# Order of the opening steps (first encoder groups and second-block transposes) in the static schedule of a two-layer GNN kernel

A Trainium2 kernel in raw Bass, reviewed for correctness before it was run.

## The reference

~~~python
import numpy as np
import jax
import jax.numpy as jnp
def _softmax(x, axis=-1):
    return jax.nn.softmax(x, axis=axis)
def _gelu(x):
    return jax.nn.gelu(x, approximate=True)
def _silu(x):
    return jax.nn.silu(x)
def _sigmoid(x):
    return jax.nn.sigmoid(x)
def _layernorm(x, axis=-1, eps=1e-05):
    m = jnp.mean(x, axis=axis, keepdims=True)
    v = jnp.var(x, axis=axis, keepdims=True)
    return (x - m) / jnp.sqrt(v + eps)
def _scatter_add(tgt, idx, src, axis=0):
    return tgt.at[idx].add(src)
def _segment_sum(src, seg, n):
    return jax.ops.segment_sum(src, seg, n)
kernel_name = 'mk_gnn_preln_d2_gnn_r8_d3d61d'
def setup_inputs(seed: int=0):
    np.random.seed(seed)
    _w = jnp.asarray
    def _rec_inputs():
        import jax
        import jax.numpy as jnp
        _gk = jax.random.key(seed)
        x = 0.5 + 0.2886 * jax.random.normal(jax.random.fold_in(_gk, 1), (1250, 1024), jnp.float32)
        src = jax.random.randint(jax.random.fold_in(_gk, 2), (20000,), 0, 1250, jnp.int32)
        dst = jax.random.randint(jax.random.fold_in(_gk, 3), (20000,), 0, 1250, jnp.int32)
        _o = jnp.argsort(dst, stable=True)
        src = src[_o]
        dst = dst[_o]
        edge_weight = jax.random.uniform(jax.random.fold_in(_gk, 12), (20000,), jnp.float32, 0.0, 0.999998)
        return (x, src, dst, edge_weight)
    x, src, dst, edge_weight = _rec_inputs()
    def _L0_gnn_setup():
        import jax, jax.numpy as jnp
        import numpy as np
        N_NODES = 6250
        N_EDGES = 100000
        IN_SIZE = 1024
        EMB = 500
        key = jax.random.key(seed)
        ks = jax.random.split(key, 9)
        x = jax.random.uniform(ks[0], (N_NODES, IN_SIZE), dtype=jnp.float32)
        edge_index = jax.random.randint(ks[1], (2, N_EDGES), 0, N_NODES, dtype=jnp.int32)
        edge_weight = jax.random.uniform(ks[2], (N_EDGES,), dtype=jnp.float32)
        s = 0.05
        wenc = jax.random.normal(ks[3], (EMB, IN_SIZE), dtype=jnp.float32) * s
        benc = jax.random.normal(ks[4], (EMB,), dtype=jnp.float32) * s
        wdec = jax.random.normal(ks[5], (IN_SIZE, EMB), dtype=jnp.float32) * s
        bdec = jax.random.normal(ks[6], (IN_SIZE,), dtype=jnp.float32) * s
        conv_weight = jax.random.normal(ks[7], (EMB, EMB), dtype=jnp.float32) * 0.1
        lin_weight = jax.random.normal(ks[8], (EMB, EMB), dtype=jnp.float32) * 0.1 + jnp.eye(EMB, dtype=jnp.float32)
        return {'x': x, 'edge_index': edge_index, 'edge_weight': edge_weight, 'wenc': wenc, 'benc': benc, 'wdec': wdec, 'bdec': bdec, 'conv_weight': conv_weight, 'lin_weight': lin_weight}
    _L0_gnn_all = _L0_gnn_setup()
    _L0_gnn_in = {k: v for k, v in _L0_gnn_all.items() if k in ('wenc', 'benc', 'wdec', 'bdec', 'conv_weight', 'lin_weight')}
    del _L0_gnn_all
    def _L1_gnn_setup():
        import jax, jax.numpy as jnp
        import numpy as np
        N = 2500
        E = 40000
        D_IN = 1024
        D_OUT = 1024
        key = jax.random.key(seed)
        k1, k2, k3, k4 = jax.random.split(key, 4)
        x = jax.random.normal(k1, (N, D_IN), dtype=jnp.float32)
        edge_index = jax.random.randint(k2, (2, E), 0, N, dtype=jnp.int64)
        W = jax.random.normal(k3, (D_OUT, D_IN), dtype=jnp.float32) * (1.0 / np.sqrt(D_IN))
        b = jax.random.normal(k4, (D_OUT,), dtype=jnp.float32) * 0.01
        return {'x': x, 'edge_index': edge_index, 'W': W, 'b': b}
    _L1_gnn_all = _L1_gnn_setup()
    _L1_gnn_in = {k: v for k, v in _L1_gnn_all.items() if k in ('W', 'b')}
    del _L1_gnn_all
    return {'x': x, 'src': src, 'dst': dst, 'edge_weight': edge_weight, 'L0_gnn_wenc': _L0_gnn_in['wenc'], 'L0_gnn_benc': _L0_gnn_in['benc'], 'L0_gnn_wdec': _L0_gnn_in['wdec'], 'L0_gnn_bdec': _L0_gnn_in['bdec'], 'L0_gnn_conv_weight': _L0_gnn_in['conv_weight'], 'L0_gnn_lin_weight': _L0_gnn_in['lin_weight'], 'L1_gnn_W': _L1_gnn_in['W'], 'L1_gnn_b': _L1_gnn_in['b']}
def reference(x, src, dst, edge_weight, L0_gnn_wenc, L0_gnn_benc, L0_gnn_wdec, L0_gnn_bdec, L0_gnn_conv_weight, L0_gnn_lin_weight, L1_gnn_W, L1_gnn_b):
    import jax
    import jax.numpy as jnp
    def _L0_gnn_ref(x, edge_index, edge_weight, wenc, benc, wdec, bdec, conv_weight, lin_weight):
        import jax, jax.numpy as jnp
        import numpy as np
        N_NODES = 6250
        N_EDGES = 100000
        IN_SIZE = 1024
        EMB = 500
        h = jax.nn.sigmoid(x @ wenc.T + benc)
        h2 = h @ conv_weight
        src, dst = (edge_index[0], edge_index[1])
        msgs = h2[src] * edge_weight[:, None]
        agg = jax.ops.segment_sum(msgs, dst, num_segments=x.shape[0])
        hout = agg + h @ lin_weight.T
        p = hout @ wdec.T + bdec
        return p
    def _L1_gnn_ref(x, edge_index, W, b):
        import jax, jax.numpy as jnp
        import numpy as np
        N = 2500
        E = 40000
        D_IN = 1024
        D_OUT = 1024
        num_nodes = x.shape[0]
        self_idx = jnp.arange(num_nodes, dtype=edge_index.dtype)
        ei = jnp.concatenate([edge_index, jnp.stack([self_idx, self_idx], axis=0)], axis=1)
        row, col = (ei[0], ei[1])
        h = jnp.einsum('nd,od->no', x, W) + b
        deg = jnp.zeros((num_nodes,), dtype=h.dtype).at[row].add(1.0)
        deg_inv_sqrt = deg ** (-0.5)
        norm = deg_inv_sqrt[row] * deg_inv_sqrt[col]
        msg = norm[:, None] * h[col]
        out = jax.ops.segment_sum(msg, row, num_segments=num_nodes)
        return out
    edge_index = jnp.stack([src, dst])
    h = jnp.maximum(_layernorm(x, axis=-1), 0.0)
    x = x + _L0_gnn_ref(h, edge_index, edge_weight, L0_gnn_wenc, L0_gnn_benc, L0_gnn_wdec, L0_gnn_bdec, L0_gnn_conv_weight, L0_gnn_lin_weight)
    h = jnp.maximum(_layernorm(x, axis=-1), 0.0)
    x = x + _L1_gnn_ref(h, edge_index, L1_gnn_W, L1_gnn_b)
    return x
_drawn_inputs = setup_inputs
def setup_inputs(seed=0):
    import zlib
    import numpy as np
    out = dict(_drawn_inputs(seed))
    spreads = {}
    factors = {'L0_gnn_benc': 2.943, 'L0_gnn_bdec': 8.0, 'L1_gnn_b': 64.0}
    for name, (base, spread) in spreads.items():
        noise = np.random.default_rng([zlib.crc32(name.encode()), seed]).standard_normal(out[name].shape)
        drawn = base * np.exp(spread * noise) if base else spread * noise
        out[name] = jnp.asarray(drawn.astype(out[name].dtype))
    for name, factor in factors.items():
        out[name] = (out[name] * factor).astype(out[name].dtype)
    return out
~~~

## The kernel before

This version failed with a data race:

~~~text
PsumBankConflict: PSUM bank conflict (core 0): Activation READ(bank5) and the earlier PE WRITE(bank5) both use PSUM bank 5, partitions 0-31, and nothing orders them: the earlier instruction is PE instruction #88 and engine Activation is only synchronized with PE instructions through #84. Two engines may not access one 2048-byte PSUM bank within the same 32-partition quadrant at the same time, reads included and whether or not their bytes overlap (here partitions 0-127 on PE and 0-127 on Activation): the bank is one single-ported RAM per partition and the hardware does not arbitrate. On trn2 the NEFF runs to completion and NRT reports TRAINIUM_NC_ERROR_TYPE_PSUM_COLLISION (NRT_EXEC_COMPLETED_WITH_ERR, code 1004), a colliding read can return corrupted data and a colliding Activation or DVE write is mostly dropped; measured for every pairing of a PE write, an Activation read or write and a DVE read or write in one block, clean across quadrants and across banks. Order the two with a semaphore wait, or put them on different banks. (neuron-cc's scheduler fences such pairs, in a pass concourse does not run; Tile serializes the accesses to each PSUM bank.)
Prior Instruction I-3317 :  PE Matmult out=[dt.float32@bank5_set+384:[[512, 128], [1, 128]]] in=[dt.float32@ident_56_set:[[128, 128], [1, 128]], dt.float32@h0_3_101_set+128:[[1024, 128], [1, 128]]] start_tensor_calc=True stop_tensor_calc=True is_transpose=True tile_size=(128, 128) tile_position=(0, 0)  update:S[acc_ready]++1
[cut]
~~~

Parts that the change does not touch are left out, as marked.

~~~python
from contextlib import ExitStack
import concourse.bass as bass
from concourse import mybir
ALU = mybir.AluOpType
ACT = mybir.ActivationFunctionType
AX = mybir.AxisListType.X
F32 = mybir.dt.float32
F32R = mybir.dt.float32r
F16 = mybir.dt.float16
BF16 = mybir.dt.bfloat16
I32 = mybir.dt.int32
U32 = mybir.dt.uint32
NODES, D, F, EDGES = 1250, 1024, 500, 20000
P = 128
T = 10
KD = D // P
KF = 4
FP = KF * P
B = 2 * P
NB = 5
S = 500
NS = 3
W = 25
NW = NODES // W
WS = S // W
WC = W * T
SUB = 5
SD = W // SUB
KC = SD * T
ROWS = NODES // SD
EP = 125
RG = ROWS // EP
ALIGN = 16
ROW = 128
HC = EDGES // ALIGN // EP
CH = EDGES // EP
RING = 3
UNITS = 4
STG = 4
XBANKS = 6
LATE = 2
XRING = 6
WPARTS = 3
LAG = 2
SIGS = 4
FIRST = 6
AHEAD = 2
OPEN = 4.0
PAIR = 2
HSCALE = 1024.0
MAGIC = 12582912.0
EPS = 1e-5
KEY, SLO, W1, W2, W3 = range(5)
NODESP = P * T
HK = KD // 2
LEFTS = 4
ZCOLS = 2 * P * NB
PRODUCTS = (
    ((0, 1), 0, (0, 0)),
    ((0, 0), 1, (0, 0)),
    ((0, 0), 1, (1, 0)),
    ((1, 0), 1, (1, 1)),
    ((0, 1), 1, (0, 1)),
    ((0, 0), 2, (1, 1)),
    ((1, 1), 2, (1, 0)),
)
NP = len(PRODUCTS)
FINAL = {out: p for p, (_, _, out) in enumerate(PRODUCTS)}
CHAIN = {p: max([q for q in range(p) if PRODUCTS[q][1] == PRODUCTS[p][1]], default=None) for p in range(NP)}
LEFT_SUMS = {2: ((0, 0), (1, 0), (0, 0)), 4: ((0, 1), (0, 1), (0, 0)), 5: ((0, 0), (1, 1), (0, 0))}
RIGHTS = (
    (3, (0, 1), (0, 0)),
    (2, (1, 1), "before"),
    (6, (1, 0), "before"),
    (5, (1, 1), (0, 1)),
    (4, (1, 1), None),
    (0, (1, 0), None),
    (1, (0, 0), None),
)
NK = len(RIGHTS) - 2
RIGHT_AT = ((1, 2), (1, 13), (13, 14), (24, 24), (None, 25), (None, 34), (None, 36))
TRADES = ((0, 2), (1, None), (2, 3), (None, 4), (3, None), (4, 5), (None, 6))
def tile_rows(t):
    return min(P, NODES - P * t)
def feat_rows(f):
    return min(P, F - P * f)
def block_cols(b):
    return min(B, NODES - B * b)
def agg_cols(n):
    return min(S, NODES - S * n)
def schedule():
    def turn(b):
        return [("t", b, q) for q in range(KD // 2)]
    def statistics(b):
        return [("stats", 2 * b), ("stats", 2 * b + 1), ("var", 2 * b, 2 * b + 2), ("scale", 2 * b, 2 * b + 2)]
    def norms(b):
        return [("norm", 2 * b), ("norm", 2 * b + 1)]
    def encoder(b):
        return [("e", b, f) for f in range(KF)]
    def mix(*lists):
        return [s for _, _, s in sorted(((j + 0.5) / len(l), i, s) for i, l in enumerate(lists) for j, s in enumerate(l))]
    cut_we = [("cut", "we", k) for k in range(KD)]
    cut_wc = [("cut", "wc", k) for k in range(KF)]
    cut_wl = [("cut", "wl", k) for k in range(KF)]
    opening = [("swl", 0, f) for f in range(KF)]
    def lo(*groups):
        return [("lo", *g) for g in groups]
    t0, t1, e = turn(0), turn(1), encoder(0)
    first, second, third = statistics(0), statistics(1), statistics(2)
    steps = [("idents",)] + first + [("starts",), second[0], norms(0)[0], second[1], norms(0)[1]] + cut_we[:3]
    steps += t0[:2] + lo(t0[0]) + [second[2], t0[2]] + lo(t0[1]) + [t0[3]] + lo(t0[2]) + cut_we[3:6] + [second[3], cut_we[6]]
    steps += lo(t0[3]) + [cut_we[7]] + norms(1)
    steps += [third[0], e[0], t1[0], e[1], ("parts",), third[1], t1[1], third[2]] + t1[2:] + lo(e[0]) + norms(2)[:1] + lo(t1[0])
    steps += [third[3]] + lo(e[1]) + [e[2], ("fields",)] + lo(e[2], t1[1], t1[2]) + [e[3]] + lo(t1[3]) + norms(2)[1:]
    dense = [("edges",)]
    for b in range(1, NB):
        eb = encoder(b)
        dense += eb[:1] + (turn(b + 1) if b + 1 < NB else [])
        if b == NB - 2:
            dense += [("load", "wc")]
        if b + 2 < NB:
            dense += mix(eb[1:], statistics(b + 2) + norms(b + 2))
        elif b + 1 < NB:
            dense += eb[1:]
        else:
            dense += eb[1:2] + mix(eb[2:], cut_wc)
    dense += [("load", "wl")] + [("g", t) for t in range(4)] + mix(cut_wl, [("g", t) for t in range(4, T)]) + opening[:2]
    def due(w):
        return w + OPEN * (NW - w) / NW
    stream = [(0, ("hot", 0)), (0, ("hot", 1))]
    for w in range(NW):
        stream += [(due(w), ("win", w))]
        if w == WS + STG:
            stream += [(due(w), ("raw", 0))]
        if w + 2 < NW:
            stream += [(due(w), ("hot", w + 2))]
    begin = dense.index(("edges",)) + 1
    total, spent, late = sum(s[0] in ("e", "g", "swl") for s in dense[begin:]), 0, [e[3]]
    for i, s in enumerate(dense + [("end",)]):
        while stream and i >= begin and (stream[0][0] * total <= spent * NW or s[0] == "end"):
            if stream[0][1] == ("hot", 0):
                steps += [("lo", *g) for g in late]
                late = []
            steps += [stream.pop(0)[1]]
            if len(late) > LAG:
                steps += [("lo", *late.pop(0))]
        if s[0] != "end":
            steps += [s]
            if i >= begin:
                spent += s[0] in ("e", "g", "swl")
        if s[0] in ("e", "g", "t", "edges"):
            late += [s]
        if len(late) > LAG:
            steps += [("lo", *late.pop(0))]
    steps += [("lo", *g) for g in late]
    steps += [("general",)]
    sums = list(range(T))
    for n in range(NS):
        if n:
            steps += [("swl", n, f) for f in range(KF)]
        units = [("unit", n, k) for k in range(T)]
        steps += units[:AHEAD] + (opening[2:] if n == 0 else [])
        for k in range(T):
            steps += units[k + AHEAD:k + AHEAD + 1]
            steps += [("sk", n, k)]
            if n == 0:
                steps += [("degree", k)] + ([("flip", k)] if k < T - 2 else [])
            if (n, k) == (1, 0):
                steps += [("degrees",), ("row",), ("flip", T - 2), ("flip", T - 1)]
            if n == 1 and k > 2:
                steps += [("rowsum", sums.pop(0)) for _ in range(1 if k in (4, 6) else 2) if sums]
            if n == NS - 1 and k % 2 and k > 1:
                steps += [("cut", "wd", k // 2 - 1)]
        if n + 1 < NS:
            steps += [("raw", n + 1)] + ([("load", "wd")] if n == 1 else [])
        steps += [("s", n)]
    for t in range(T):
        steps += [("p", t), ("stats1", t), ("roots1", t), ("norm1", t)]
        if t:
            steps += [("h1lo", t - 1)]
    steps += [("h1lo", T - 1), ("load", "w1")]
    steps += [("layer1",), ("bias",)]
    shares = [("share", t) for t in range(T)]
    products = [(p, b) for p in range(NP) for b in range(NB)]
    for b in range(NB):
        for f in range(KD):
            steps += [("z", b, f)]
            if b < 3 and f % 2:
                steps += shares[:1]
                shares = shares[1:]
            here = KD * b + f
            for i, (_, _, minus) in enumerate(RIGHTS):
                if minus and RIGHT_AT[i][0] == here:
                    steps += [("mix", i, k) for k in range(HK)]
            for i in range(len(RIGHTS)):
                if RIGHT_AT[i][1] == here:
                    steps += [("right", i, k) for k in range(HK)]
        steps += [("fold", b)]
        if b >= NB - LEFTS + 1:
            steps += [("left", *products[b - NB + LEFTS - 1])]
    steps += [("trade",)]
    for i, (p, b) in enumerate(products):
        steps += [("sum", *s) for s in products[i + LEFTS:i + LEFTS + 1] if s[0] in LEFT_SUMS]
        steps += [("left", *s) for s in products[i + LEFTS - 1:i + LEFTS]]
        steps += [("o", p, b)]
        if b == NB - 1 and p + 2 < NP:
            steps += [("fetch", p + 2)]
    return steps
def build(nc, x, edge_rows, heads_dst, nat_src, nat_dst, nat_w,
          wenc, benc, wdec, wconv, wlin, w1, b1, out):
    adj = nc.dram_tensor("adj_scratch", (P, NW, WC), F32).ap()
    rest = nc.dram_tensor("rest_scratch", (P, T, NODES), F16).ap()
    row = nc.dram_tensor("row_scratch", (T, P), F32).ap()
    kept = nc.dram_tensor("right_scratch", (NK, P, 2, HK, D // 2), F32).ap()
    STEPS = schedule()
    banks_of, before_in_bank, accs, frees, his, last, turns = {}, {}, {}, {}, {}, {}, {}
    def bank_for(g, first, n):
        i = turns.get((first, n), 0)
        turns[first, n] = i + 1
        banks_of[g] = first + i % n
        before_in_bank[g] = last.get(banks_of[g])
        last[banks_of[g]] = g
    dense = (0, XBANKS)
    for s in STEPS:
        if s[0] == "p":
            dense = (0, 8)
        if s[0] == "swl":
            bank_for(("s", s[1], s[2]), *dense)
        elif s[0] in ("t", "e", "g", "z", "edges"):
            bank_for(s, *dense)
        elif s[0] == "o":
            if CHAIN[s[1]] is None:
                bank_for(s, *dense)
            else:
                banks_of[s] = banks_of["o", CHAIN[s[1]], s[2]]
                last[banks_of[s]] = s
        elif s[0] == "p":
            for i in range(2):
                bank_for((*s, i), *dense)
        if s[0] in ("t", "e", "g", "z", "s", "p", "o", "edges"):
            parts = {"s": KF, "p": 2}.get(s[0])
            for g in [s] if parts is None else [(*s, i) for i in range(parts)]:
                accs[g] = len(accs)
                if s[0] != "z":
                    frees[g] = len(frees)
                if s[0] in ("t", "g", "s"):
                    his[g] = len(his)
    nth = {(p, b): p * NB + b for p in range(NP) for b in range(NB)}
    sums = {s: i + 1 for i, s in enumerate([s for s in STEPS if s[0] in ("fold", "sum")])}
    mixes = {s[1:]: i + 1 for i, s in enumerate([s for s in STEPS if s[0] == "mix"])}
    made = {p: i for i, (p, _, _) in enumerate(RIGHTS)}
    cuts = {s: i for i, s in enumerate([s for s in STEPS if s[0] == "cut"])}
    with ExitStack() as ctx:
        base = (nc.sbuf_base + 31) // 32 * 32
        def at(name, shape, dt, off):
            n = 1
            for s in shape[1:]:
                n *= s
            assert base + off + n * (2 if dt in (F16, BF16) else 4) <= nc.sbuf_usable_end, name
            return nc.alloc_sbuf_tensor_at(name, shape, dt, offset=base + off)
        def sem(name):
            return ctx.enter_context(nc.semaphore(name))
        top = [0]
        def small(name, shape, dt):
            n = 1
            for s in shape[1:]:
                n *= s
            off = top[0]
            top[0] += (n * (2 if dt in (F16, BF16) else 4) + 31) // 32 * 32
            return at(name, shape, dt, off)
        kkey = small("kkey", [128, ROWS, 2], BF16)
        skey = small("skey", [128, ROWS, 2], BF16)
        wq = small("wq", [128, ROWS, WPARTS, 2], BF16)
        iota_s = small("iota_s", [128, 128], BF16)
        a2_rest = at("a2_rest", [P, T, B], F16, 0)
        dis_row = at("dis_row", [P, NODESP], F32, 0)
        assert top[0] >= T * B * 2
        iota_k = small("iota_k", [128, WC], BF16)
        ident = small("ident", [128, 128], F32)
        ident16 = small("ident16", [128, 128], F16)
        identb = small("identb", [128, 128], BF16)
        lane = small("lane", [128, 128], F32)
        pcol = small("pcol", [128, 1], F32)
        ones = small("ones", [128, 2], F32)
        half16 = small("half16", [128, 1], F16)
        benc_c = small("benc_c", [P, KF], F32)
        stats = small("stats", [P, 2, 2, 6], F32)
        mv = small("mv", [P, T, 2], F32)
        std = small("std", [P, T], F32)
        rstd = small("rstd", [P, T], F32)
        nbias = small("nbias", [P, T], F32)
        deg = small("deg", [P, T], F32)
        dsq = small("dsq", [P, T], F32)
        dis = small("dis", [P, T], F32)
        dis_s = small("dis_s", [P, T], F32)
        dis_u = small("dis_u", [P, T], F32)
        dis16 = small("dis16", [P, T, 2], F16)
        csum = small("csum", [P, T], F32)
        cb = small("cb", [P, T], F32)
        minus_half = small("minus_half", [P, 2], F32)
        epsc = small("epsc", [P, 1], F32)
        wbase = small("wbase", [EP, RG], F32)
        start_f = small("start_f", [EP, RG], F32)
        start = small("start", [EP, RG], U32)
        cap = small("cap", [EP, 1], F32)
        missed = small("missed", [1, 1], I32)
        dacc = small("dacc", [P, WC], F32)
        R_HT = (top[0] + 31) // 32 * 32
        R_C = R_HT + 40000
        R_H0T = R_HT + 4 * KD * ZCOLS + 4 * 8192 + 1024
        R_STG = R_H0T + 32768
        R_RAW = R_STG + 4000 + SIGS * B * 4
        R_G = R_RAW + 20000
        R_OX = R_G + 40960
        R_X = R_OX + (RING * SUB * (256 + 8 * KC) + 31) // 32 * 32
        R_END = R_X + 4 * 4096
# ... lines 317 to 370 left out
        bank = [ctx.enter_context(nc.psum_tensor(f"bank{i}", [128, 512], F32)) for i in range(8)]
# ... lines 372 to 470 left out
        def cut_lo(eng, ops, s):
            raw_w, parts = cut_of[s[1]]
            eng.wait_ge(cut_hi, cuts[s] + 1)
            ops.tensor_tensor(parts[1][:, s[2], :], raw_w[:, s[2], :], parts[0][:, s[2], :].bitcast(F32),
                              ALU.subtract).then_inc(cut_ready[s[1]], 1)
        def loaded(eng, name, k):
            eng.wait_ge(we_in[k * 2 // KD] if name == "we" else cut_in[name], 16)
        def side(b, place):
            t, h = place
            return zs[:, HK * h:HK * (h + 1), P * (2 * b + t):P * (2 * b + t + 1)]
        def slot_of(i):
            return (i + 1) % 2
        def left_free(eng, p, b):
            i = nth[p, b] - LEFTS
# ... lines 485 to 487 left out
        def _(sp):
            def rows(a, t):
                return a[P * t:P * t + tile_rows(t), :]
            def load_raw(n, done):
                sp.dma_start(raw[:, 0:agg_cols(n) // W, :, :].rearrange("p w s d -> p w (s d)"),
# ... lines 493 to 500 left out
            for s in STEPS:
# ... lines 502 to 529 left out
                elif s[:2] == ("load", "w1"):
                    def fourth(h):
                        return w1[512 * h[0]:512 * (h[0] + 1), 512 * h[1]:512 * (h[1] + 1)].rearrange("(k p) f -> p k f", p=P)
                    def bring(i):
                        _, first, minus = RIGHTS[i]
# ... lines 535 to 608 left out
        def _(pool):
# ... lines 610 to 624 left out
            for s in STEPS:
# ... lines 626 to 634 left out
                elif s[0] == "var":
                    t0, t1 = s[1:]
                    pool.wait_ge(var_ready, t0 // 2 + 1)
                    nc.gpsimd.tensor_tensor(std[:, t0:t1], dis[:, t0:t1], minus_half[:, 0:t1 - t0], ALU.pow).then_inc(power_ready, 1)
                elif s[0] == "general":
                    pool.wait_ge(missed_ready, 1)
# ... lines 641 to 669 left out
        def _(act):
# ... lines 671 to 679 left out
            for s in STEPS:
# ... lines 681 to 694 left out
                elif s[0] == "cut":
                    raw_w, parts = cut_of[s[1]]
                    loaded(act, s[1], s[2])
                    nc.scalar.copy(parts[0][:, s[2], :], raw_w[:, s[2], :]).then_inc(cut_hi, 1)
                elif s[0] == "t":
                    b, q = s[1:]
# ... lines 701 to 719 left out
                elif s[0] == "g":
# ... lines 721 to 723 left out
                    nc.scalar.copy(g_[0][0:n, t, :], bank[banks_of[s]][0:n, 0:F]).then_inc(hi_ready, 1)
                elif s[0] == "parts":
                    act.wait_ge(rows_in, 16 * RG)
                    sf, df, a = [e[:] for e in er[0:3]]
# ... lines 728 to 829 left out
        def _(dve):
# ... lines 831 to 857 left out
            for s in STEPS:
# ... lines 859 to 871 left out
                elif s[0] == "var":
                    t0, t1 = s[1:]
                    dve.wait_ge(iotas, 11)
                    dve.wait_ge(mv_ready, t1)
                    v.tensor_scalar(dis[:, t0:t1], mv[:, t0:t1, 1], EPS, None, ALU.add).then_inc(var_ready, 1)
                elif s[0] == "scale":
                    t0, t1 = s[1:]
                    y, q, var = std[:, t0:t1], dsq[:, t0:t1], dis[:, t0:t1]
                    dve.wait_ge(power_ready, t0 // 2 + 1)
                    link(v.scalar_tensor_tensor(q, y, -0.5, y, ALU.mult, ALU.mult))
                    link(v.tensor_tensor(q, q, var, ALU.mult))
                    link(v.scalar_tensor_tensor(rstd[:, t0:t1], q, 1.5, y, ALU.add, ALU.mult))
                    v.scalar_tensor_tensor(nbias[:, t0:t1], mv[:, t0:t1, 0], -1.0, rstd[:, t0:t1], ALU.mult, ALU.mult).then_inc(rstd_ready, 1)
                elif s[0] == "cut":
                    cut_lo(dve, v, s)
                elif s[0] == "fields":
# ... lines 888 to 901 left out
                    v.scalar_tensor_tensor(f[KEY], a, 1.0, sf, ALU.add, ALU.mult).then_inc(fields_ready, 1)
                elif s == ("lo", "edges"):
                    s = s[1:]
                    acc_done(dve, s)
# ... lines 906 to 908 left out
                elif s[0] == "hot":
# ... lines 910 to 923 left out
                    v.tensor_tensor(o_key[:, r, :, 1:, :].rearrange("p w n (c i) -> p w n c i", i=2), key.unsqueeze(2).broadcast_to(shape),
                                    wq[:, ws, :, :].unsqueeze(3).broadcast_to(shape), ALU.mult).then_inc(pair_ready, 1)
                elif s[:2] == ("lo", "t"):
                    s = s[1:]
                    b, q = s[1:]
                    n = block_cols(b)
                    hi_done(dve, s)
                    v.tensor_tensor(h0T[b % 2][1][:, 2 * q:2 * q + 2, 0:n],
                                    bank[banks_of[s]][:, 0:2 * B].rearrange("p (k n) -> p k n", k=2)[:, :, 0:n],
                                    h0T[b % 2][0][:, 2 * q:2 * q + 2, 0:n].bitcast(F32), ALU.subtract).then_inc(bank_free, 1)
                elif s[:2] == ("lo", "e"):
                    b, f = s[2:]
                    m, n = feat_rows(f), block_cols(b)
                    dve.wait_ge(sig_ready, b * KF + f + 1)
                    v.tensor_tensor(hT[1][0:m, f, B * b:B * b + n], sig[0:m, (b * KF + f) % SIGS, 0:n],
                                    hT[0][0:m, f, B * b:B * b + n].bitcast(F32), ALU.subtract).then_inc(bank_free, 1)
                elif s[:2] == ("lo", "g"):
                    s = s[1:]
                    t = s[1]
# ... lines 943 to 1149 left out
        def _(pe):
            def take(g):
                if before_in_bank[g] is not None:
                    read_done(pe, before_in_bank[g])
                elif banks_of[g] >= XBANKS:
                    pe.wait_ge(stage_ready, NW)
                return bank[banks_of[g]]
            def product(o, lhs, rhs, first, last):
                pe.matmul(o, lhs[0], rhs[0], start=first, stop=False, skip_group_check=True)
                pe.matmul(o, lhs[0], rhs[1], start=False, stop=False, skip_group_check=True)
                return pe.matmul(o, lhs[1], rhs[0], start=False, stop=last, skip_group_check=True)
            def layer1_z(o, b, f, tiles, parts):
                c = block_cols(b)
                for k in tiles:
                    n = tile_rows(k)
                    pe.wait_ge(h1_ready, k + 1)
                    pe.wait_ge(flipped, 16 * T)
                    for part in parts:
                        if part:
                            pe.wait_ge(rest_again, 16 * (b + 1))
                        moving = a2_rest[0:n, k, 0:c] if part else a2[0:n, k, B * b:B * b + c]
                        for i in range(2):
                            ins = pe.matmul(o, h1[i][0:n, k, 128 * f:128 * (f + 1)], moving,
                                            start=(k == 0 and part == 0 and i == 0),
                                            stop=(k == T - 1 and part == parts[-1] and i == 1),
                                            skip_group_check=True)
                return ins
            def layer1(parts):
                for s in STEPS[STEPS.index(("layer1",)) + 1:]:
                    if s[0] == "bias":
                        if len(parts) > 1:
                            o = bank[0]
                            read_done(pe, ("p", T - 1, 1))
# ... lines 1183 to 1194 left out
                    elif s[0] == "z":
                        b, f = s[1:]
                        c = block_cols(b)
                        if b == 0 and f < FIRST:
                            if f == 0:
                                banks = []
                                for i in range(FIRST):
                                    banks += [take(("z", 0, i))]
                                    layer1_z(banks[i][:, 0:c], 0, i, range(T - LATE), parts)
                            ins = layer1_z(banks[f][:, 0:c], 0, f, range(T - LATE, T), parts)
                        else:
                            ins = layer1_z(take(s)[:, 0:c], b, f, range(T), parts)
                        ins.then_inc(acc_ready, 1)
                    elif s[0] == "o":
# ... lines 1209 to 1372 left out
def kernel(**inputs):
# ... lines 1374 to 1377 left out
    def rows(v, pad):
        v = np.concatenate([v, np.full(ROW + ALIGN, pad, v.dtype)]).view(np.int32)
        return np.lib.stride_tricks.sliding_window_view(v, ROW)[0:EDGES + ALIGN:ALIGN]
    def natural(v):
        return np.ascontiguousarray(v.reshape(EP, CH))
    def padded(v):
        return np.ascontiguousarray(np.concatenate([v, np.zeros((FP - len(v), *v.shape[1:]), v.dtype)]))
    arrays = {
        "x": a["x"],
# ... lines 1387 to 1396 left out
    args = [nc.dram_tensor(n, v.shape, mybir.dt.from_np(v.dtype), kind="ExternalInput").ap() for n, v in arrays.items()]
    out = nc.dram_tensor("out", (NODES, D), F32, kind="ExternalOutput").ap()
    build(nc, *args, out)
    r = run_bass_kernel_spmd(nc, [arrays], core_ids=[0])
    return r.results[0]["out"]
~~~

## The change

The change reorders the opening of the static schedule so that the first two encoder groups of block 0 stand next to each other, ahead of the first transpose group of block 1. `accs`, and the ring of six dense PSUM banks, are numbered from `STEPS`. With the new order the `acc_ready` value ScalarE waits for should match the order in which TensorE finishes its groups, which removes the bank 5 conflict. The helper `lo` is also defined a little earlier, with no change in what it does.

~~~diff
--- before.py
+++ after.py
@@ -96,22 +96,22 @@
     def norms(b):
         return [("norm", 2 * b), ("norm", 2 * b + 1)]
     def encoder(b):
         return [("e", b, f) for f in range(KF)]
+    def lo(*groups):
+        return [("lo", *g) for g in groups]
     def mix(*lists):
         return [s for _, _, s in sorted(((j + 0.5) / len(l), i, s) for i, l in enumerate(lists) for j, s in enumerate(l))]
     cut_we = [("cut", "we", k) for k in range(KD)]
     cut_wc = [("cut", "wc", k) for k in range(KF)]
     cut_wl = [("cut", "wl", k) for k in range(KF)]
     opening = [("swl", 0, f) for f in range(KF)]
-    def lo(*groups):
-        return [("lo", *g) for g in groups]
     t0, t1, e = turn(0), turn(1), encoder(0)
     first, second, third = statistics(0), statistics(1), statistics(2)
     steps = [("idents",)] + first + [("starts",), second[0], norms(0)[0], second[1], norms(0)[1]] + cut_we[:3]
     steps += t0[:2] + lo(t0[0]) + [second[2], t0[2]] + lo(t0[1]) + [t0[3]] + lo(t0[2]) + cut_we[3:6] + [second[3], cut_we[6]]
     steps += lo(t0[3]) + [cut_we[7]] + norms(1)
-    steps += [third[0], e[0], t1[0], e[1], ("parts",), third[1], t1[1], third[2]] + t1[2:] + lo(e[0]) + norms(2)[:1] + lo(t1[0])
+    steps += [third[0], e[0], e[1], t1[0], ("parts",), third[1], t1[1], third[2]] + t1[2:] + lo(e[0]) + norms(2)[:1] + lo(t1[0])
     steps += [third[3]] + lo(e[1]) + [e[2], ("fields",)] + lo(e[2], t1[1], t1[2]) + [e[3]] + lo(t1[3]) + norms(2)[1:]
     dense = [("edges",)]
     for b in range(1, NB):
         eb = encoder(b)
~~~

## The check

The check is the build for the chip, then a run in the instruction-level simulator with its race detector on. The run must end, and the outputs must be finite and agree with the reference within bounds. The ways it can end:

A. it passes
B. a data race: two accesses to the same memory (SBUF, PSUM or DRAM) that nothing orders, a PSUM bank conflict among them
C. a semaphore race: a wait that different increments can meet, or an increment or clear that is not ordered with a wait and can change what the wait sees
D. deadlock or hang: instructions wait on each other for ever, whether the build finds the cycle, the simulator stops, or the run times out
E. NaN or inf turns up in an output or on the way
F. wrong values: finite, but they differ from the reference by more than the check allows
G. a read of memory that was never written or still holds another tile's data, or an access out of bounds
H. the build refuses the kernel: no space, an operand or instruction that the hardware rules do not allow, or a check of the builder such as low-precision accumulation
I. the chip stops the program with an error

## The review, before the run

**The earlier fault.** ScalarE read bank 5 (`t(1,0)`) while ordered only after PE #84; the transposes of that group end at #88. In the old order `accs` numbered e0=4, t(1,0)=5, e1=6. The report fits a PE that finishes e0 and e1 as a pair (`PAIR = 2`) before that transpose, so the sixth `acc_ready` belonged to e1. The PE body is not shown, so this is an inference. Now e0=4, e1=5, t(1,0)=6, which agrees with such a PE. This fault looks closed.

**Banks now.**
- t(0,0..3) take 0-3, e0 4, e1 5, t(1,0..3) 0-3, e2 4, e3 5, edges 0, e(1,0) 1.
- The pair e0/e1 meets two fresh banks, so neither waits for a reader.

**`bank_free`: the doubtful place.** `frees[g] = len(frees)` numbers groups in the order of the main steps. The opening increments come from VectorE's `("lo", ...)` steps, each ending in `.then_inc(bank_free, 1)`, in the order those stand in `STEPS`. Waits by count need the two orders to agree.
- `frees`: t(0,0..3)=0-3, e0=4, e1=5, t(1,0)=6, t(1,1)=7, t(1,2)=8, t(1,3)=9, e2=10, e3=11.
- `lo` order: t(0,0..3)=0-3, e0=4, t(1,0)=5, e1=6, e2=7, t(1,1)=8, t(1,2)=9, t(1,3)=10, e3=11.

The second order comes from `lo(e[0]) + norms(2)[:1] + lo(t1[0])`, then `lo(e[1])`, `lo(e[2], t1[1], t1[2])` and `lo(t1[3])`. The change swaps e1 and t(1,0) in `frees` but leaves the `lo` steps alone. The displacement of e2 was there before the change.

`read_done` is hidden. The natural body waits for `bank_free >= frees[g] + 1`, and no visible table counts `lo` steps. Taken so:
- e2 over e0 in bank 4: waits 5, and the fifth increment is e0. Safe.
- e3 over e1 in bank 5: waits 6, which is the `lo` of t(1,0), not of e1. That `lo` follows ScalarE's high copy of t(1,0), which follows its sigmoid read of e1. The bank is still safe.
- edges over t(1,0) in bank 0: waits 7, and t(1,0) is sixth. Safe.
- e(1,0) over t(1,1) in bank 1: waits 8. The eighth increment is the `lo` of e2; t(1,1) is ninth. VectorE's read of `bank[banks_of[s]]` for t(1,1) is not ordered before PE's write by this wait.

The operands of e(1,0) have the same trouble. The low half of `h0T[1]` is announced only through `bank_free`. A wait for t(1,3) asks for 10, while its `lo` is the eleventh increment. Even if PE waited for all four transposes before its first matmul, the last chunk would be read without order.

Nothing visible closes this. `("fields",)` runs on VectorE before these `lo` steps. `hot` is followed on PE only at `win`, which is due after several encoder groups. Likely timing may put VectorE first, but the detector judges order by semaphores. The Trainium skill's PSUM page says two engines in the same bank and quadrant collide even when both only read.

**Found safe.**
- `late = [e[3]]` and the FIFO after it keep `lo` and `frees` in the same order from e3 on.
- `his` counts only t, g and s groups, whose relative order is unchanged; `sig_ready` uses `b * KF + f + 1`, and e0..e3 keep their order.
- `sig` has four slots; slot 1 is reused by e(1,1), long after the `lo` of e1.
- No cycle: the `lo` of e2 needs ScalarE e2, then PE e2, which needs only the fifth increment.
- All shown `bank_free` increments come from VectorE in order, so no semaphore race shows.
- Moving `lo` above `mix` only moves a definition. Shapes, dtypes, space and arithmetic are untouched.

**Least trust:** `lo(e[2], t1[1], t1[2])` against `frees[g] = len(frees)`. The version passes only if hidden code counts `lo` steps on its own.

A 0.24, B 0.64, C 0.02, D 0.04, E 0.01, F 0.02, G 0.02, H 0.01, I 0.00

Forecast: B

## The result

The version failed with a data race.

~~~text
PsumBankConflict: PSUM bank conflict (core 0): PE WRITE(bank1) and the earlier DVE READ(bank1) both use PSUM bank 1, partitions 0-31, and nothing orders them: the earlier instruction is DVE instruction #66 and engine PE is only synchronized with DVE instructions through #65. Two engines may not access one 2048-byte PSUM bank within the same 32-partition quadrant at the same time, reads included and whether or not their bytes overlap (here partitions 0-127 on DVE and 0-127 on PE): the bank is one single-ported RAM per partition and the hardware does not arbitrate. On trn2 the NEFF runs to completion and NRT reports TRAINIUM_NC_ERROR_TYPE_PSUM_COLLISION (NRT_EXEC_COMPLETED_WITH_ERR, code 1004), a colliding read can return corrupted data and a colliding Activation or DVE write is mostly dropped; measured for every pairing of a PE write, an Activation read or write and a DVE read or write in one block, clean across quadrants and across banks. Order the two with a semaphore wait, or put them on different banks. (neuron-cc's scheduler fences such pairs, in a pass concourse does not run; Tile serializes the accesses to each PSUM bank.)
Prior Instruction I-1803 : DVE TensorTensor wait:S[hi_ready]>=6 out=[dt.float32r@h0T11_91_set+512:[[2048, 128], [1, 512]]] in=[dt.float32@bank1_set:[[512, 128], [1, 512]], dt.float32@h0T10_90_set+512:[[2048, 128], [1, 512]]] op=AluOpType.subtract  update:S[bank_free]++1
Current Instruction I-3438 :  PE Matmult wait:S[we_ready]>=1 out=[dt.float32@bank1_set:[[512, 128], [1, 256]]] in=[dt.float32r@h0T10_90_set:[[2048, 128], [1, 256]], dt.float32r@we0_96_set:[[4000, 128], [1, 128]]] start_tensor_calc=True stop_tensor_calc=False tile_size=(128, 128) tile_position=(0, 0) 
~~~

## The repair

A later version passed the same check. Against the failing version:

~~~diff
--- before.py
+++ after.py
@@ -235,22 +235,24 @@
                 banks_of[s] = banks_of["o", CHAIN[s[1]], s[2]]
                 last[banks_of[s]] = s
         elif s[0] == "p":
             for i in range(2):
                 bank_for((*s, i), *dense)
         if s[0] in ("t", "e", "g", "z", "s", "p", "o", "edges"):
             parts = {"s": KF, "p": 2}.get(s[0])
             for g in [s] if parts is None else [(*s, i) for i in range(parts)]:
                 accs[g] = len(accs)
-                if s[0] != "z":
+                if s[0] in ("s", "p", "o"):
                     frees[g] = len(frees)
                 if s[0] in ("t", "g", "s"):
                     his[g] = len(his)
+        elif s[0] == "lo":
+            frees[s[1:]] = len(frees)
     nth = {(p, b): p * NB + b for p in range(NP) for b in range(NB)}
     sums = {s: i + 1 for i, s in enumerate([s for s in STEPS if s[0] in ("fold", "sum")])}
     mixes = {s[1:]: i + 1 for i, s in enumerate([s for s in STEPS if s[0] == "mix"])}
     made = {p: i for i, (p, _, _) in enumerate(RIGHTS)}
     cuts = {s: i for i, s in enumerate([s for s in STEPS if s[0] == "cut"])}
     with ExitStack() as ctx:
         base = (nc.sbuf_base + 31) // 32 * 32
         def at(name, shape, dt, off):
             n = 1
~~~

## Which parts matter

Each of these was run through the same check:

- only the part of the repair at lines 248 to 248 (from `nth = {(p, b): p * NB + b for p in range(NP) for b in range(NB)}`) of the failing version: deadlocked ("DeadlockException: Deadlock detected! / simulate(): machine quiescent with 19 timeline(s) still parked — deadlock: /   core 0 I-1770: parked on SemWait { wait: SyncWait { sync_type: semaphore, id: 193, ant_name: Some("sig_ready"), wait_mode: sem_ge_imm, wait_value: Some(1), wait_reg: None }, receive_overhead_ns: 7 }")

## Why

The fault is a count that numbers groups in one order while the semaphore it describes is incremented in another. `frees[g] = len(frees)` numbers groups as their main steps stand in `STEPS`. The opening increments of `bank_free` come from VectorE's `("lo", ...)` steps, in the order of those steps.

The two orders differ after e0:
- `frees`, from 4: e0, e1, t(1,0), t(1,1), t(1,2), t(1,3), e2, e3.
- `lo` order, from the fifth increment: e0, t(1,0), e1, e2, t(1,1), t(1,2), t(1,3), e3.

So `frees` of t(1,1) is 7 and a wait for it asks for 8. The eighth increment belongs to e2; t(1,1) makes the ninth. The body of `read_done` is left out, so the "+1" is inferred, but it fits the message.

The message names exactly this pair. The VectorE read has `wait:S[hi_ready]>=6`; t(1,1) is the sixth group in `his`. It writes `h0T11_91_set+512`, the low half of block 1 from chunk 2, so q = 1. The TensorE write is the starting matmul of a group in bank 1 with `h0T10_90_set` and `we0_96_set`. That is e(1,0), which takes bank 1 after t(1,1).

TensorE is "only synchronized with DVE instructions through #65", and the read is #66. In `lo(e[2], t1[1], t1[2])` the step just before the `lo` of t(1,1) is that of e2. The wait is one increment short.

The reorder of e1 and t(1,0) did not create this. In the older order t(1,1) also had `frees` 7 and bank 1, and its `lo` was also ninth. The older version stopped at the bank 5 conflict first. The new order removes that report and uncovers this one. Moving `lo` above `mix` plays no part.

The repair numbers t, e, g and edges groups where they are released: `elif s[0] == "lo":` with `frees[s[1:]] = len(frees)`. The narrowed test `if s[0] in ("s", "p", "o"):` keeps the main-step numbering for those three kinds only. Now t(1,1) has 8 and its wait asks for 9, its own increment. This cures the race: a wait that was met too early becomes exact. The repaired version passed.

Both lines are needed. With only the `lo` branch, each opening group is registered at its main step and then overwritten without the dictionary growing. Its number becomes the count of groups already registered when its `lo` is reached. At the `lo` of t(0,2) and of t(0,3) that count is 4, so a wait for either asks for 5.

In step order e0's main step comes before `("lo", *e[0])`. TensorE at e0 would wait for a fifth `bank_free`, which only the `lo` of e0 gives. VectorE stands at that `lo`, waiting for `sig_ready` 1, which needs e0's product. The run shows a wait on `sig_ready` 1 without naming the engine, and the `lo` code of e0 has that wait; TensorE's wait is inferred, since its encoder code is left out. The narrowed test alone would leave t, e, g and edges without numbers (not run).

Not settled: whether the low-half operands of block 1 were also read without order. The message does show that the first matmul of e(1,0) had not waited for a tenth increment.

## On a chip

It could do harm on a chip: the increment that releases TensorE into bank 1 comes just before VectorE starts reading that bank. The Trainium skill's PSUM page says such an overlap is not arbitrated, raises `PSUM_COLLISION` (status 1004) and mostly gives the reader wrong data. Whether the two really overlap in time is not shown.

## The review in hindsight

The forecast was right, and it named the exact pair: "The eighth increment is the `lo` of e2; t(1,1) is ninth." What decided it was writing the `frees` order and the `lo` order side by side, then working through the bank reuses from e2 to e(1,0) instead of stopping at the swapped pair. That let it clear edges over t(1,0) by number, clear e3 over e1 (whose wait also meets another group's increment) by ScalarE's order, and find e(1,0) over t(1,1) as the first reuse whose bank read is left unordered.

It also saw that a repaired `accs` order did not repair `frees`, and said openly that `read_done` was hidden. Its second suspicion, the low-half operands of e(1,0), is neither confirmed nor refuted by the run. No real flaw shows.

## What to carry to other kernels

Where a wait value is computed from a schedule, number it from the steps that make the increments, not from the steps that produce the work. When a change reorders steps, write out the order of each numbering and the order of each increment, and compare every reuse of a bank, not only the groups that moved. If numbering moves to another place, take it out of the old one: doing both here gave waits too high and a deadlock.
